# Phase 2: second expert product reads its weights from the resident table; expert-stage work reordered on the engines

A Trainium2 kernel in raw Bass, reviewed for correctness before it was run.

## The reference

~~~python
import numpy as np
import jax
import jax.numpy as jnp
def _softmax(x, axis=-1):
    return jax.nn.softmax(x, axis=axis)
def _gelu(x):
    return jax.nn.gelu(x, approximate=True)
def _silu(x):
    return jax.nn.silu(x)
def _sigmoid(x):
    return jax.nn.sigmoid(x)
def _layernorm(x, axis=-1, eps=1e-5):
    m = jnp.mean(x, axis=axis, keepdims=True)
    v = jnp.var(x, axis=axis, keepdims=True)
    return (x - m) / jnp.sqrt(v + eps)
def _scatter_add(tgt, idx, src, axis=0):
    return tgt.at[idx].add(src)
def _segment_sum(src, seg, n):
    return jax.ops.segment_sum(src, seg, n)
kernel_name = 'mk_vit_tower_cls_d1_tok_img256_84b0ac'
def setup_inputs(seed: int = 0):
    np.random.seed(seed)
    _w = jnp.asarray
    def _rec_inputs():
        import jax
        import jax.numpy as jnp
        _rk = jax.random.key(seed)
        x = (-0.000392918 + 0.999932 * jax.random.normal(jax.random.fold_in(_rk, 1), (16, 512, 512, 1), jnp.float32))
        cls_tok = 0.02 * jax.random.normal(jax.random.fold_in(_rk, 5), (1, 1, 256), jnp.float32)
        return x, cls_tok
    x, cls_tok = _rec_inputs()
    def _L0_tok_setup():
        import jax, jax.numpy as jnp
        import numpy as np
        IMG = 512
        P1 = 8
        P0 = 16
        NP1 = (IMG // P1) ** 2
        NP0 = (IMG // P0) ** 2
        D1 = P1 * P1
        D0 = P0 * P0
        def _extract_patches(x, p):
            B, H, W, C = x.shape
            gh, gw = (H // p, W // p)
            x = x.reshape(B, gh, p, gw, p, C).transpose(0, 1, 3, 2, 4, 5)
            return x.reshape(B, gh * gw, p * p * C)
        def _unpatch(flat, p, img):
            B = flat.shape[0]
            e = img // p
            x = flat.reshape(B, e, e, p, p, 1).transpose(0, 1, 3, 2, 4, 5)
            return x.reshape(B, img, img, 1)
        key = jax.random.key(seed)
        k1, k2, k3 = jax.random.split(key, 3)
        return {'x': jax.random.normal(k1, (64, IMG, IMG, 1), dtype=jnp.float32), 'pos_emb': jax.random.normal(k2, (NP1, D1), dtype=jnp.float32) * 0.02, 'dense_w': jax.random.normal(k3, (D0, D0), dtype=jnp.float32) * (1.0 / np.sqrt(D0)), 'dense_b': jnp.zeros((D0,), dtype=jnp.float32)}
    _L0_tok_all = _L0_tok_setup()
    _L0_tok_in = {k: v for k, v in _L0_tok_all.items() if k in ('pos_emb', 'dense_w', 'dense_b', )}
    del _L0_tok_all
    def _L0_attn_setup():
        import jax, jax.numpy as jnp
        import numpy as np
        GAMMA = 0.96875
        ROPE_THETA = 10000.0
        def _rope(x):
            B, S, d = x.shape
            inv_freq = 1.0 / ROPE_THETA ** (jnp.arange(0, d, 2, dtype=jnp.float32) / d)
            angles = jnp.arange(S, dtype=jnp.float32)[:, None] * inv_freq[None, :]
            cos = jnp.cos(angles).astype(x.dtype)
            sin = jnp.sin(angles).astype(x.dtype)
            xs = x.reshape(B, S, d // 2, 2)
            x0, x1 = (xs[..., 0], xs[..., 1])
            out = jnp.stack([x0 * cos - x1 * sin, x1 * cos + x0 * sin], axis=-1)
            return out.reshape(B, S, d)
        def _decay_mask(S, dtype):
            n = jnp.arange(S)[:, None]
            m = jnp.arange(S)[None, :]
            diff = n - m
            D = jnp.exp(jnp.maximum(diff, 0).astype(jnp.float32) * np.log(GAMMA))
            return jnp.where(diff >= 0, D, 0.0).astype(dtype)
        key = jax.random.key(seed)
        k1, k2, k3, k4 = jax.random.split(key, 4)
        H = 256
        X = jax.random.normal(k1, (4, 8192, H), dtype=jnp.float32)
        W_Q = jax.random.normal(k2, (H, H), dtype=jnp.float32) / H
        W_K = jax.random.normal(k3, (H, H), dtype=jnp.float32) / H
        W_V = jax.random.normal(k4, (H, H), dtype=jnp.float32) / H
        return {'X': X, 'W_Q': W_Q, 'W_K': W_K, 'W_V': W_V}
    _L0_attn_all = _L0_attn_setup()
    _L0_attn_in = {k: v for k, v in _L0_attn_all.items() if k in ('W_Q', 'W_K', 'W_V', )}
    del _L0_attn_all
    def _L0_ffn_setup():
        import jax, jax.numpy as jnp
        import numpy as np
        NUM_EXPERTS = 8
        TOP_K = 2
        B, S, D = (8, 8192, 256)
        def _moe(tokens, router_w, w1, b1, w2, b2):
            N = tokens.shape[0]
            E = router_w.shape[0]
            logits = tokens.astype(jnp.float32) @ router_w.astype(jnp.float32).T
            probs = jax.nn.softmax(logits, axis=-1)
            rw, re = jax.lax.top_k(probs, TOP_K)
            if TOP_K > 1:
                rw = rw / jnp.maximum(rw.sum(-1, keepdims=True), 1e-12)
            rw = rw.astype(tokens.dtype)
            combine = jnp.zeros((N, E), tokens.dtype).at[jnp.arange(N)[:, None], re].set(rw)
            out = tokens
            for e in range(E):
                h = jax.nn.gelu(tokens @ w1[e] + b1[e], approximate=False)
                y = h @ w2[e] + b2[e]
                out = out + combine[:, e:e + 1] * y
            return out
        key = jax.random.key(seed)
        ks = jax.random.split(key, 4)
        scale = 1.0 / np.sqrt(D).astype(np.float32)
        return {'input_embeddings': jax.random.normal(ks[0], (B, S, D), jnp.float32), 'router_w': jax.random.normal(ks[1], (NUM_EXPERTS, D), jnp.float32) * scale, 'w1': jax.random.normal(ks[2], (NUM_EXPERTS, D, D), jnp.float32) * scale, 'b1': jnp.zeros((NUM_EXPERTS, D), jnp.float32), 'w2': jax.random.normal(ks[3], (NUM_EXPERTS, D, D), jnp.float32) * scale, 'b2': jnp.zeros((NUM_EXPERTS, D), jnp.float32)}
    _L0_ffn_all = _L0_ffn_setup()
    _L0_ffn_in = {k: v for k, v in _L0_ffn_all.items() if k in ('router_w', 'w1', 'b1', 'w2', 'b2', )}
    del _L0_ffn_all
    return {
        "x": x,
        "cls_tok": cls_tok,
        "L0_tok_pos_emb": _L0_tok_in["pos_emb"],
        "L0_tok_dense_w": _L0_tok_in["dense_w"],
        "L0_tok_dense_b": _L0_tok_in["dense_b"],
        "L0_attn_W_Q": _L0_attn_in["W_Q"],
        "L0_attn_W_K": _L0_attn_in["W_K"],
        "L0_attn_W_V": _L0_attn_in["W_V"],
        "L0_ffn_router_w": _L0_ffn_in["router_w"],
        "L0_ffn_w1": _L0_ffn_in["w1"],
        "L0_ffn_b1": _L0_ffn_in["b1"],
        "L0_ffn_w2": _L0_ffn_in["w2"],
        "L0_ffn_b2": _L0_ffn_in["b2"],
    }
def reference(x, cls_tok, L0_tok_pos_emb, L0_tok_dense_w, L0_tok_dense_b, L0_attn_W_Q, L0_attn_W_K, L0_attn_W_V, L0_ffn_router_w, L0_ffn_w1, L0_ffn_b1, L0_ffn_w2, L0_ffn_b2):
    import jax
    import jax.numpy as jnp
    def _L0_tok_ref(x, pos_emb, dense_w, dense_b):
        import jax, jax.numpy as jnp
        import numpy as np
        IMG = 512
        P1 = 8
        P0 = 16
        NP1 = (IMG // P1) ** 2
        NP0 = (IMG // P0) ** 2
        D1 = P1 * P1
        D0 = P0 * P0
        def _extract_patches(x, p):
            B, H, W, C = x.shape
            gh, gw = (H // p, W // p)
            x = x.reshape(B, gh, p, gw, p, C).transpose(0, 1, 3, 2, 4, 5)
            return x.reshape(B, gh * gw, p * p * C)
        def _unpatch(flat, p, img):
            B = flat.shape[0]
            e = img // p
            x = flat.reshape(B, e, e, p, p, 1).transpose(0, 1, 3, 2, 4, 5)
            return x.reshape(B, img, img, 1)
        flat = _extract_patches(x, P1)
        encoded = flat + pos_emb
        restored_img = _unpatch(encoded, P1, IMG)
        restored = _extract_patches(restored_img, P0)
        return restored @ dense_w + dense_b
    def _L0_attn_ref(X, W_Q, W_K, W_V):
        import jax, jax.numpy as jnp
        import numpy as np
        GAMMA = 0.96875
        ROPE_THETA = 10000.0
        def _rope(x):
            B, S, d = x.shape
            inv_freq = 1.0 / ROPE_THETA ** (jnp.arange(0, d, 2, dtype=jnp.float32) / d)
            angles = jnp.arange(S, dtype=jnp.float32)[:, None] * inv_freq[None, :]
            cos = jnp.cos(angles).astype(x.dtype)
            sin = jnp.sin(angles).astype(x.dtype)
            xs = x.reshape(B, S, d // 2, 2)
            x0, x1 = (xs[..., 0], xs[..., 1])
            out = jnp.stack([x0 * cos - x1 * sin, x1 * cos + x0 * sin], axis=-1)
            return out.reshape(B, S, d)
        def _decay_mask(S, dtype):
            n = jnp.arange(S)[:, None]
            m = jnp.arange(S)[None, :]
            diff = n - m
            D = jnp.exp(jnp.maximum(diff, 0).astype(jnp.float32) * np.log(GAMMA))
            return jnp.where(diff >= 0, D, 0.0).astype(dtype)
        B, S, _ = X.shape
        D = _decay_mask(S, X.dtype)
        Q = _rope(X @ W_Q)
        K = _rope(X @ W_K)
        V = X @ W_V
        ret = jnp.einsum('bqd,bkd->bqk', Q, K) * D[None]
        return ret @ V
    def _L0_ffn_ref(input_embeddings, router_w, w1, b1, w2, b2):
        import jax, jax.numpy as jnp
        import numpy as np
        NUM_EXPERTS = 8
        TOP_K = 2
        B, S, D = (8, 8192, 256)
        def _moe(tokens, router_w, w1, b1, w2, b2):
            N = tokens.shape[0]
            E = router_w.shape[0]
            logits = tokens.astype(jnp.float32) @ router_w.astype(jnp.float32).T
            probs = jax.nn.softmax(logits, axis=-1)
            rw, re = jax.lax.top_k(probs, TOP_K)
            if TOP_K > 1:
                rw = rw / jnp.maximum(rw.sum(-1, keepdims=True), 1e-12)
            rw = rw.astype(tokens.dtype)
            combine = jnp.zeros((N, E), tokens.dtype).at[jnp.arange(N)[:, None], re].set(rw)
            out = tokens
            for e in range(E):
                h = jax.nn.gelu(tokens @ w1[e] + b1[e], approximate=False)
                y = h @ w2[e] + b2[e]
                out = out + combine[:, e:e + 1] * y
            return out
        b, s, d = input_embeddings.shape
        tokens = input_embeddings.reshape(b * s, d)
        return _moe(tokens, router_w, w1, b1, w2, b2).reshape(b, s, d)
    h = _L0_tok_ref(x, L0_tok_pos_emb, L0_tok_dense_w, L0_tok_dense_b)
    h = jnp.concatenate([jnp.broadcast_to(cls_tok, (h.shape[0], 1, h.shape[2])), h], axis=1)
    h = h + _L0_attn_ref(_layernorm(h, axis=-1), L0_attn_W_Q, L0_attn_W_K, L0_attn_W_V)
    h = h + _L0_ffn_ref(_layernorm(h, axis=-1), L0_ffn_router_w, L0_ffn_w1, L0_ffn_b1, L0_ffn_w2, L0_ffn_b2)
    return h
_drawn_inputs = setup_inputs
def setup_inputs(seed=0):
    import zlib
    import numpy as np
    out = dict(_drawn_inputs(seed))
    spreads = {'L0_tok_dense_b': (0.0, 0.1), 'L0_ffn_b1': (0.0, 0.326), 'L0_ffn_b2': (0.0, 0.1)}
    factors = {'cls_tok': 32.355}
    for name, (base, spread) in spreads.items():
        noise = np.random.default_rng([zlib.crc32(name.encode()), seed]).standard_normal(out[name].shape)
        drawn = base * np.exp(spread * noise) if base else spread * noise
        out[name] = jnp.asarray(drawn.astype(out[name].dtype))
    for name, factor in factors.items():
        out[name] = (out[name] * factor).astype(out[name].dtype)
    return out
~~~

## The kernel before

This version passed the check below.

Parts that the change does not touch are left out, as marked.

~~~python
from contextlib import ExitStack
import numpy as np
import concourse.bass as bass
from concourse import mybir
F32 = mybir.dt.float32
F32R = mybir.dt.float32r
U32 = mybir.dt.uint32
I32 = mybir.dt.int32
BF16 = mybir.dt.bfloat16
ALU = mybir.AluOpType
ACT = mybir.ActivationFunctionType
AX = mybir.AxisListType
P = 128
IMG, PATCH = 512, 16
B = 16
D = 256
KC = D // P
S = (IMG // PATCH) ** 2
TILES = 4
W = TILES * P
NJ = S // W
NB = B * NJ
E = 8
GAMMA = 0.96875
DECAY = GAMMA ** P
EPS = 1e-5
TOKENS = B * (S + 1)
REC = D + 16
AT_SHARE, AT_ROW = D, D + E
REGION = TOKENS + W
DUMMY = E
NX = (2 * TOKENS + E * (W - 1)) // W
STEPS = 4
NX = -(-NX // STEPS) * STEPS
MIN_X = -(-2 * TOKENS // W)
MOST = -(-TOKENS // W)
def vit_kernel(nc, x_fm, pos_fm, dense_w, dense_b, cls_rows, wq, wk, wv, router_fm, w1, b1_fm, w2, b2,
               rope, mask, ident, iota, before, rows, cls_row, pad_row, starts, steps, numbers, hi_lo, out):
    assert NX - MOST > 0
    records = nc.dram_tensor("records", [E * REGION + NX * W, REC], F32, kind="Internal").ap()
    top = ExitStack()
    with top:
        def sem(name):
            return top.enter_context(nc.semaphore(name))
# ... lines 45 to 47 left out
        def sb(name, shape, dt=F32):
            return top.enter_context(nc.sbuf_tensor(name, shape, dt))
        pair = [top.enter_context(nc.psum_tensor(f"pair{n}", [P, 2, 512], F32)) for n in range(4)]
        raw = sb("raw", [P, E, 2, KC, D])
        expert_of = sb("expert_of", [P, NX], I32)
        record_of = sb("record_of", [P, NX], I32)
        phase1(nc, sem, wait, pair, raw, expert_of, record_of, records, x_fm, pos_fm, dense_w, dense_b, cls_rows,
               wq, wk, wv, router_fm, w1, w2, rope, mask, ident, iota, before, rows, cls_row, pad_row, starts, steps,
               numbers, out)
        phase2(nc, sem, wait, pair, raw, expert_of, record_of, records, b1_fm, b2, ident, hi_lo, out)
def phase1(nc, sem, wait, pair, raw, expert_of, record_of, records, x_fm, pos_fm, dense_w, dense_b, cls_rows,
           wq, wk, wv, router_fm, w1, w2, rope, mask, ident, iota, before, rows, cls_row, pad_row, starts, steps,
           numbers, out):
    ctx = ExitStack()
    with ctx:
        def sb(name, shape, dt=F32):
            return ctx.enter_context(nc.sbuf_tensor(name, shape, dt))
# ... lines 65 to 180 left out
        LOADS = 20 * 16
        ROUTE = 13
        PLACE = 5
        SCATTERS = 16 * 2 * TILES
# ... lines 185 to 213 left out
        def _(sp):
            for dst, src in ((ident_sb[:, :], ident), (mask_sb[:, :], mask), (iota_sb[:, :], iota),
                             (h0[:, 0, 0, :], cls_rows), (router_sb[:, :, :], router_fm),
                             (dense_sb[:, :, :], dense_w.rearrange("(k p) n -> p k n", p=P)),
# ... lines 218 to 224 left out
                             (rope_sb[:, 0:2, :, :], rope[:, 0:2]), (rope_sb[:, 2:4, :, :], rope[:, 2:4])):
                sp.dma_start(dst, src).then_inc(loaded, 16)
            def load_x(i, j):
                wait(sp, h0_mm, 2 * own(i, j, -2))
                sp.dma_start(x_sb[:, j, :, :], x_fm[bass.ds(NJ * i + j, 1)].rearrange("a p k t -> (a p) k t"))\
                    .then_inc(x_loaded[j], 16)
            def store_r(i, j):
                sp.wait_ge(r_done, both(i, j))
                sp.dma_start(out[bass.ds(i * (S + 1) + 1 + j * W, W)].rearrange("(c p) n -> p c n", p=P),
                             r_sb[:, j, :, :]).then_inc(r_stored[j], 16)
            load_x(0, 0)
# ... lines 236 to 254 left out
            for e in range(E):
                end = nc.values_load(end_of[0:1, e:e + 1], engines=[sp.engine], min_val=e * REGION,
                                     max_val=e * REGION + TOKENS)
                sp.dma_start(records[bass.ds(end, W)].rearrange("(p c) n -> p c n", p=P), pad[:, :, :])\
                    .then_inc(pads_stored, 16)
            sp.wait_ge(pads_stored, 16 * (NX - MIN_X + 1 + E))
# ... lines 261 to 265 left out
        def _(pe):
            def split_product(dst, x, w, x_stationary):
                passes = [(k, a, b) for k in range(KC) for a, b in ((0, 1), (1, 0), (0, 0))]
                for n, (k, a, b) in enumerate(passes):
                    lhs, rhs = (x[a](k), w[b](k)) if x_stationary else (w[b](k), x[a](k))
                    mm = pe.matmul(dst, lhs, rhs, start=(n == 0), stop=(n == len(passes) - 1))
                return mm
            def half_bank(buf, c, width=D):
                return buf[:, c // 2, (c % 2) * D:(c % 2) * D + width]
            def transpose_tiles(src, dst, ready, base, tiles, done):
                for k in range(KC):
                    for c in range(tiles):
                        if k == 0:
                            pe.wait_ge(ready, base + c + 1)
                        mm = pe.transpose(dst[:, k, c * P:(c + 1) * P], src[:, c, k * P:(k + 1) * P], ident_sb[:, :])
                    mm.then_inc(done, 1)
            def project(i, j):
# ... lines 283 to 293 left out
            def qkv(i, j):
# ... lines 295 to 298 left out
                x = (lambda k: a_hi[:, k, :]), (lambda k: a_lo[:, k, :])
                for m, (dst, done) in enumerate(((pair[0], q_mm), (pair[1], k_mm))):
                    if m == 1:
                        wait(pe, z_done, states_through(i, j, -2) + 2 if lives(i, j, -1) else 0)
                    for f in range(KC):
                        w = [lambda k, half=half: half[:, m, k, f * P:(f + 1) * P] for half in (qkv_hi, qkv_lo)]
                        split_product(dst[:, f, :], x, w, False).then_inc(done, 1)
                wait(pe, z_done, states_through(i, j, -1))
                for c in range(TILES):
                    x = [lambda k, half=half: half[:, k, c * P:(c + 1) * P] for half in (a_hi, a_lo)]
                    w = [lambda k, half=half: half[:, 2, k, :] for half in (qkv_hi, qkv_lo)]
                    mm = split_product(half_bank(pair[2], c), x, w, True)
                    if c % 2:
                        mm.then_inc(v_mm, 1)
# ... lines 313 to 326 left out
            def state_steps(i, j):
                pe.wait_ge(p_done, own(i, j))
                pe.wait_ge(placed, both(i, j, -2))
                for c in state_tiles(j):
                    if c % 2 == 0:
                        pe.wait_ge(kt_done, 2 * own(i, j, -1) + 1 + c // 2)
                    for k in range(KC):
                        mm = pe.matmul(pair[1 + c // 2][:, c % 2, k * D:(k + 1) * D],
                                       kt_sb[:, c, k * P:(k + 1) * P], v_sb[:, j, c, :], start=True, stop=True)
                    mm.then_inc(dz_mm, 1)
            def retention(i, j):
                pe.wait_ge(p_done, own(i, j))
                pe.wait_ge(lg_done, both(i, j, -1))
                for c in range(TILES):
                    if c > 0 or j > 0:
                        pe.wait_ge(z_done, states_through(i, j, -1) + c)
                    for k in range(KC):
                        pe.matmul(half_bank(pair[3], c), q_sb[:, j, k, c * P:(c + 1) * P],
                                  z_sb[:, j * TILES + c, k, :], start=(k == 0), stop=False)
                    mm = pe.matmul(half_bank(pair[3], c), p_sb[:, c, :], v_sb[:, j, c, :], start=False, stop=True)
                    if c % 2:
                        mm.then_inc(o_mm, 1)
# ... lines 349 to 361 left out
            def ranks(parts):
                dst = pair[1][:, 1, 0:(TILES + 1) * E]
                pe.matmul(dst[:, 0:TILES * E], before_bf[0:parts, 0, :],
                          taken[0:parts, :, :].rearrange("p c e -> p (c e)"), start=True, stop=False)
                for c in range(TILES - 1):
                    later = TILES - 1 - c
                    pe.matmul(dst[:, (c + 1) * E:TILES * E].rearrange("p (c e) -> p c e", e=E),
                              before_bf[0:parts, 1, :], taken[0:parts, c:c + 1, :].to_broadcast([parts, later, E]),
                              start=False, stop=(c == TILES - 2))
                for c in range(TILES):
                    mm = pe.matmul(dst[:, TILES * E:], before_bf[0:parts, 1, :], taken[0:parts, c, :],
                                   start=(c == 0), stop=(c == TILES - 1))
                mm.then_inc(rank_mm, 1)
# ... lines 375 to 384 left out
            for m in range(3):
                x = [lambda k, half=half: half[:, k, 0:P] for half in (a_hi, a_lo)]
                w = [lambda k, half=half: half[:, m, k, :] for half in (qkv_hi, qkv_lo)]
                mm = split_product(half_bank(pair[2], m), x, w, True)
            mm.then_inc(cls_mm, 1)
            pe.wait_ge(cls_qkv, 3)
            for k in range(KC):
                mm = pe.matmul(pair[3][:, 0, k * D:(k + 1) * D], k0[0:1, k * P:(k + 1) * P], v0[0:1, :],
                               start=True, stop=True)
            mm.then_inc(cls_mm, 1)
            pe.wait_ge(posw_done, 1)
# ... lines 396 to 433 left out
        def _(act):
            def copy_banks(dst, src, need, count, done):
                for m in range(2):
                    act.wait_ge(need, count + m + 1)
                    act.activation(dst(m), src[:, m, :], ACT.Copy).then_inc(done, 1)
            def split_a(i, j):
                wait(act, v_mm, 2 * own(i, j, -1))
# ... lines 441 to 483 left out
        def _(dve):
            def norm(which, src, dst, tiles, turn_no, free):
                for c in range(tiles):
                    ins = dve.bn_stats(stats[which][:, c, :], src[:, c, :])
# ... lines 488 to 495 left out
                for c in range(tiles):
                    dve.tensor_scalar(dst[:, c, :], src[:, c, :], moments[which][:, c, 0:1], rstd[which][:, c:c + 1],
                                      ALU.subtract, ALU.mult).then_inc(normed[which], 1)
            def two_tiles(buf, m):
# ... lines 500 to 514 left out
            def rotate(i, j, m):
                src, mm = ((pair[0], q_mm), (pair[1], k_mm))[m]
                wait(dve, rope_done, 2 * own(i, j, -1) + m)
                dve.wait_ge(mm, 2 * own(i, j))
                for dst, table in ((by_cos, 2 * m), (by_sin, 2 * m + 1)):
                    ins = dve.tensor_tensor(dst[:, :, :], src[:, :, :],
                                            rope_sb[:, table, j:j + 1, :].to_broadcast([P, 2, W]), ALU.mult)
                ins.then_inc(rope_mult, 1)
# ... lines 523 to 554 left out
            def router(tiles, turn_no, j):
                T = slice(0, tiles)
# ... lines 557 to 711 left out
            step(dve.tensor_tensor(past_blocks[:, :, :], past[:, :, :], by_expert(blocks_of, NX), ALU.mult))
            steps_landed()
            step(dve.tensor_reduce(skipped[:, :], past_blocks[:, :, :], AX.X, ALU.add))
            steps_landed()
            step(dve.tensor_tensor(skipped[:, :], numbers_sb[:, :], skipped[:, :], ALU.subtract))
            steps_landed()
            step(dve.tensor_scalar(skipped[:, :], skipped[:, :], float(W), None, ALU.mult))
            steps_landed()
            step(dve.scalar_tensor_tensor(record_f[:, :], expert_f[:, :], float(REGION), skipped[:, :], ALU.mult,
                                          ALU.add))
            step(dve.tensor_scalar(real_expert[:, :], expert_f[:, :], float(E - 1), None, ALU.min))
            steps_landed()
            step(dve.tensor_copy(record_of[:, :], record_f[:, :]))
            step(dve.tensor_copy(expert_of[:, :], real_expert[:, :]))
            steps_landed()
            for j in range(NJ):
                dve.wait_ge(scattered[j], SCATTERS * B)
            dve.wait_ge(cls_scattered, 32)
            dve.sem_inc(tables_done, 1)
        @block.gpsimd
        def _(pool):
            def inverse_deviation(which, tiles, turn_no):
                wait_apart(pool, moments_done[which], turn_no + 1)
                pool.tensor_scalar(var_eps[which][:, 0:tiles], moments[which][:, 0:tiles, 1], EPS, None, ALU.add)\
                    .then_inc(var_done[which], 1)
                pool.wait_ge(var_done[which], turn_no + 1)
                pool.tensor_tensor(rstd[which][:, 0:tiles], var_eps[which][:, 0:tiles], half[:, 0:tiles], ALU.pow)\
                    .then_inc(rstd_done[which], 1)
            def rotate(i, j, m):
                if m == 0:
                    wait(pool, o_mm, 2 * own(i, j, -2))
                    dst = q_sb[:, j, :, :]
                else:
                    wait(pool, kt_mm, 2 * own(i, j, -1))
                    dst = k_sb[:, :, :]
                pool.wait_ge(rope_mult, 2 * own(i, j, -1) + m + 1)
                pool.tensor_tensor(dst[:, 0, :], by_cos[:, 0, :], by_sin[:, 1, :], ALU.subtract)
                pool.tensor_tensor(dst[:, 1, :], by_cos[:, 1, :], by_sin[:, 0, :], ALU.add).then_inc(rope_done, 1)
            def residual(i, j):
                wait(pool, r_stored[j], 16 * i)
                if isinstance(i, int) and i == j == 0:
                    pool.wait_ge(cls_stored, 16)
                pool.wait_ge(normed[1], TILES * own(i, j) + 1)
                pool.tensor_tensor(r_sb[:, j, :, :], h1[:, :, :], rec[:, j, :, 0:D], ALU.add).then_inc(r_done, 1)
            def scatter(i, j):
                wait_apart(pool, row_done, 2 * own(i, j, -1) + 1)
                for c in range(TILES):
                    for n in range(2):
                        pool.indirect_dma_start(records, bass.IndirectOffsetOnAxis(ap=place_of[:, j, n, c:c + 1], axis=0),
                                                rec[:, j, c, :], None).then_inc(scattered[j], 16)
            pool.wait_ge(half_set, 1)
            inverse_deviation(0, 1, 0)
            pool.wait_ge(loaded, LOADS)
            whole = "p m k n -> p (m k n)"
            pool.tensor_scalar(qkv_hi[:, :, :, :].rearrange(whole), qkv_sb[:, :, :, :].rearrange(whole), 1.0, 0.0,
                               ALU.mult, ALU.add).then_inc(split_hi, 1)
            pool.wait_ge(split_hi, 1)
            pool.tensor_tensor(qkv_lo[:, :, :, :].rearrange(whole), qkv_sb[:, :, :, :].rearrange(whole),
                               qkv_hi[:, :, :, :].rearrange(whole).bitcast(F32), ALU.subtract).then_inc(qkv_split, 1)
            inverse_deviation(1, 1, 0)
            pool.wait_ge(normed[1], 1)
            pool.tensor_tensor(r_sb[:, 1, 0, :], h1[:, 0, :], rec[:, 1, 0, 0:D], ALU.add).then_inc(r_done, 1)
            pool.wait_ge(place_steps, PLACE)
            for n in range(2):
                pool.indirect_dma_start(records, bass.IndirectOffsetOnAxis(ap=place_of[0:B, 1, n, 0:1], axis=0),
                                        rec[0:B, 1, 0, :], None).then_inc(cls_scattered, 16)
            inverse_deviation(0, TILES, 1)
            def turn(i, j):
                if lives(i, j, 0):
                    rotate(i, j, 0)
                    rotate(i, j, 1)
                if lives(i, j, -1):
                    inverse_deviation(1, TILES, both(i, j, -2))
                if lives(i, j, 1):
                    inverse_deviation(0, TILES, both(i, j, 0))
                if lives(i, j, -1):
                    residual(image(i, j, -1), parity(j, -1))
                if lives(i, j, -2):
                    scatter(image(i, j, -2), j)
            schedule(pool, turn)
def phase2(nc, sem, wait, pair, raw, expert_of, record_of, records, b1_fm, b2, ident, hi_lo, out):
    ctx = ExitStack()
    with ctx:
        def sb(name, shape, dt=F32):
            return ctx.enter_context(nc.sbuf_tensor(name, shape, dt))
        SIDE = 2 * KC * D
        every = sb("every", [P, E, 2 * SIDE + D], F32R)
        b1_sb = sb("b1_sb", [P, E, KC])
        b2_sb = sb("b2_sb", [2, E, D])
        b2_hi = sb("b2_hi", [2, E, D], F32R)
        b2_lo = sb("b2_lo", [2, E, D])
        b2_top = sb("b2_top", [2, E, D])
        hi_lo_sb = sb("hi_lo_sb", [2, 2])
        ident_sb = sb("ident_p2", [P, P])
        ones_row = sb("ones_row", [2, P], F32R)
        w1_sb = sb("w1_sb", [P, 2, SIDE], F32R)
        w2_sb = sb("w2_sb", [P, 2, SIDE + D], F32R)
        bias = sb("bias", [P, 2, KC])
        share = sb("share", [P, 2, TILES])
        x_in = sb("x_in", [P, STEPS, TILES, REC])
        x_hi = sb("x_hi", [P, KC, W], F32R)
        x_lo = sb("x_lo", [P, KC, W], F32R)
        g = raw[:, 0:2, :, :, :].rearrange("p o k a n -> p o k (a n)")
        y_sb = raw[:, 2:4, :, :, :].rearrange("p o m k n -> p o (m k) n")
        g_hi = sb("g_hi", [P, 2, KC, W], F32R)
        g_lo = sb("g_lo", [P, 2, KC, W], F32R)
        apart = sem("apart_p2")
        small_in, w_hi_done, w_lo_done, b2_steps = sem("small_in"), sem("w_hi_done"), sem("w_lo_done"), sem("b2_steps")
        x_loaded = [sem(f"records_in{n}") for n in range(STEPS)]
        t_mm, x_hi_done, x_lo_done = sem("t_mm"), sem("x_hi_done"), sem("x_lo_done")
        w1_here, w2_here = sem("w1_here"), sem("w2_here")
        h_mm, gelu_done, g_hi_done, g_lo_done = sem("h_mm"), sem("gelu_done"), sem("g_hi_done"), sem("g_lo_done")
        y_mm, y_done = sem("y_mm"), sem("y_done")
        added = [sem(f"added{n}") for n in range(STEPS)]
        ADDS = 16 * TILES
        def own(i, j, d=0):
            return STEPS * i + j + d + 1
        def lives(i, j, d):
            return not isinstance(i, int) or 0 <= STEPS * i + j + d < NX
        def at(i, j, d):
            return i + (j + d) // STEPS, (j + d) % STEPS
        def schedule(eng, turn):
            for j in range(STEPS):
                turn(0, j)
            with eng.Fori(1, NX // STEPS - 1) as i:
                for j in range(STEPS):
                    turn(i, j)
            for j in range(STEPS):
                turn(NX // STEPS - 1, j)
        block = ctx.enter_context(nc.Block())
        @block.sync
        def _(sp):
            def load(i, j):
                wait(sp, added[j], ADDS * i)
                first = nc.values_load(record_of[0:1, bass.ds(STEPS * i + j, 1)], engines=[sp.engine], min_val=0,
                                       max_val=E * REGION + (NX - 1) * W)
                sp.dma_start(x_in[:, j, :, :], records[bass.ds(first, W)].rearrange("(p c) n -> p c n", p=P))\
                    .then_inc(x_loaded[j], 16)
            for j in range(STEPS):
                load(0, j)
                if j == 0:
                    for m in range(2):
                        sp.dma_start(b2_sb[m:m + 1, :, :], b2.unsqueeze(0)).then_inc(small_in, 16)
                    for dst, src in ((hi_lo_sb[:, :], hi_lo), (b1_sb[:, :, :], b1_fm), (ident_sb[:, :], ident)):
                        sp.dma_start(dst, src).then_inc(small_in, 16)
            def turn(i, j):
                if lives(i, j, STEPS):
                    load(*at(i, j, STEPS))
            schedule(sp, turn)
            for j in range(STEPS):
                sp.wait_ge(added[j], ADDS * (NX // STEPS))
        @block.tensor
        def _(pe):
            def transposes(i, j):
                pe.wait_ge(x_loaded[j], 16 * (i + 1))
                wait(pe, x_hi_done, 2 * own(i, j, -1))
                wait(pe, x_lo_done, 2 * own(i, j, -1))
                for k in range(KC):
                    for c in range(TILES):
                        mm = pe.transpose(pair[0][:, k, c * P:(c + 1) * P], x_in[:, j, c, k * P:(k + 1) * P],
                                          ident_sb[:, :])
                    mm.then_inc(t_mm, 1)
            def first(i, j):
                o = j % 2
                pe.wait_ge(x_hi_done, 2 * own(i, j))
                pe.wait_ge(x_lo_done, 2 * own(i, j))
                pe.wait_ge(w1_here, own(i, j))
                wait(pe, gelu_done, 2 * own(i, j, -2))
                w = w1_sb[:, o, :].rearrange("p (h k n) -> p h k n", h=2, k=KC)
                for f in range(KC):
                    n = 0
                    for k in range(KC):
                        for h, x in ((1, x_hi), (0, x_lo), (0, x_hi)):
                            mm = pe.matmul(pair[1 + 2 * o][:, f, :], w[:, h, k, f * P:(f + 1) * P], x[:, k, :],
                                           start=(n == 0), stop=(n == 3 * KC - 1))
                            n += 1
                    mm.then_inc(h_mm, 1)
            def second(i, j):
                o = j % 2
                pe.wait_ge(g_lo_done, own(i, j))
                pe.wait_ge(w2_here, own(i, j))
                wait(pe, y_done, own(i, j, -1))
                w = w2_sb[:, o, 0:SIDE].rearrange("p (h k n) -> p h k n", h=2, k=KC)
                for c in range(TILES):
                    dst = pair[2][:, c // 2, (c % 2) * D:(c % 2) * D + D]
                    pe.matmul(dst, ones_row[:, :], w2_sb[0:2, o, SIDE:SIDE + D], start=True, stop=False)
                    n = 0
                    for k in range(KC):
                        for x, h in ((g_hi, 1), (g_lo, 0), (g_hi, 0)):
                            mm = pe.matmul(dst, x[:, o, k, c * P:(c + 1) * P], w[:, h, k, :], start=False,
                                           stop=(n == 3 * KC - 1))
                            n += 1
                mm.then_inc(y_mm, 1)
            pe.wait_ge(small_in, 16 * 5)
            pe.wait_ge(b2_steps, 6)
            transposes(0, 0)
            first(0, 0)
            transposes(0, 1)
            def turn(i, j):
                if lives(i, j, 1):
                    first(*at(i, j, 1))
                if lives(i, j, 2):
                    transposes(*at(i, j, 2))
                second(i, j)
            schedule(pe, turn)
        @block.scalar
        def _(act):
            def high_x(i, j):
                for k in range(KC):
                    wait(act, h_mm, 2 * own(i, j, -1))
                    act.wait_ge(t_mm, 2 * own(i, j, -1) + k + 1)
                    act.activation(x_hi[:, k, :], pair[0][:, k, :], ACT.Copy).then_inc(x_hi_done, 1)
            def gelu(i, j):
                o = j % 2
                wait(act, g_lo_done, own(i, j, -2))
                act.wait_ge(w1_here, own(i, j))
                for f in range(KC):
                    act.wait_ge(h_mm, 2 * own(i, j, -1) + f + 1)
                    act.activation(g[:, o, f, :], pair[1 + 2 * o][:, f, :], ACT.Gelu, bias=bias[:, o, f:f + 1])\
                        .then_inc(gelu_done, 1)
                wait(act, y_mm, own(i, j, -2))
                act.wait_ge(gelu_done, 2 * own(i, j))
                act.activation(g_hi[:, o, :, :], g[:, o, :, :], ACT.Copy).then_inc(g_hi_done, 1)
            for e in range(E):
                for m in range(2):
                    act.activation(every[:, e, m * SIDE:m * SIDE + KC * D],
                                   raw[:, e, m, :, :].rearrange("p k n -> p (k n)"), ACT.Copy).then_inc(w_hi_done, 1)
            high_x(0, 0)
            gelu(0, 0)
            high_x(0, 1)
            def turn(i, j):
                if lives(i, j, 1):
                    gelu(*at(i, j, 1))
                if lives(i, j, 2):
                    high_x(*at(i, j, 2))
            schedule(act, turn)
        @block.vector
        def _(dve):
            def expert(i, j):
                return nc.values_load(expert_of[0:1, bass.ds(STEPS * i + j, 1)], engines=[dve.engine], min_val=0,
                                      max_val=E - 1)
            def low_x(i, j):
                for k in range(KC):
                    dve.wait_ge(x_hi_done, 2 * own(i, j, -1) + k + 1)
                    dve.tensor_tensor(x_lo[:, k, :], pair[0][:, k, :], x_hi[:, k, :].bitcast(F32), ALU.subtract)\
                        .then_inc(x_lo_done, 1)
            def take_w1(i, j):
                e = expert(i, j)
                wait(dve, gelu_done, 2 * own(i, j, -2))
                dve.sem_inc(apart, 1)
                dve.tensor_copy(w1_sb[:, j % 2, :], every[:, bass.ds(e, 1), 0:SIDE].rearrange("p a n -> p (a n)"))
                dve.tensor_copy(bias[:, j % 2, :], b1_sb[:, bass.ds(e, 1), :].rearrange("p a n -> p (a n)"))\
                    .then_inc(w1_here, 1)
            def take_w2(i, j):
                e = expert(i, j)
                wait(dve, y_mm, own(i, j, -2))
                wait(dve, y_done, own(i, j, -2))
                dve.sem_inc(apart, 1)
                dve.tensor_copy(w2_sb[:, j % 2, :], every[:, bass.ds(e, 1), SIDE:].rearrange("p a n -> p (a n)"))
                dve.tensor_copy(share[:, j % 2, :].unsqueeze(2), x_in[:, j, :, bass.ds(AT_SHARE + e, 1)])\
                    .then_inc(w2_here, 1)
            def low_g(i, j):
                o = j % 2
                dve.wait_ge(g_hi_done, own(i, j))
                dve.tensor_tensor(g_lo[:, o, :, :], g[:, o, :, :], g_hi[:, o, :, :].bitcast(F32), ALU.subtract)\
                    .then_inc(g_lo_done, 1)
            def weigh(i, j):
                dve.wait_ge(w2_here, own(i, j))
                dve.wait_ge(y_mm, own(i, j))
                ii, jj = at(i, j, -2)
                wait(dve, added[jj], ADDS * (ii + 1))
                for c in range(TILES):
                    ins = dve.tensor_scalar(y_sb[:, j % 2, c, :], pair[2][:, c // 2, (c % 2) * D:(c % 2) * D + D],
                                            share[:, j % 2, c:c + 1], None, ALU.mult)
                ins.then_inc(y_done, 1)
            dve.wait_ge(small_in, 16 * 5)
            dve.tensor_copy(b2_hi[:, :, :], b2_sb[:, :, :]).then_inc(b2_steps, 1)
            dve.memset(every[:, :, 2 * SIDE:].bitcast(F32), 0.0).then_inc(b2_steps, 1)
            dve.memset(ones_row[:, :].bitcast(F32), 1.0).then_inc(b2_steps, 1)
            dve.wait_ge(b2_steps, 3)
            dve.tensor_tensor(b2_lo[:, :, :], b2_sb[:, :, :], b2_hi[:, :, :].bitcast(F32), ALU.subtract)\
                .then_inc(b2_steps, 1)
            dve.tensor_scalar(b2_top[:, :, :], b2_hi[:, :, :].bitcast(F32), hi_lo_sb[:, 0:1], None, ALU.mult)\
                .then_inc(b2_steps, 1)
            dve.wait_ge(b2_steps, 5)
            dve.scalar_tensor_tensor(every[0:2, :, 2 * SIDE:], b2_lo[:, :, :], hi_lo_sb[:, 1:2], b2_top[:, :, :],
                                     ALU.mult, ALU.add).then_inc(b2_steps, 1)
            low_x(0, 0)
            for e in range(E):
                for m in range(2):
                    dve.wait_ge(w_hi_done, 2 * e + m + 1)
                    half = m * SIDE + KC * D
                    dve.tensor_tensor(every[:, e, half:half + KC * D], raw[:, e, m, :, :].rearrange("p k n -> p (k n)"),
                                      every[:, e, m * SIDE:half].bitcast(F32), ALU.subtract).then_inc(w_lo_done, 1)
            dve.wait_ge(w_lo_done, 2 * E)
            dve.wait_ge(b2_steps, 6)
            take_w1(0, 0)
            take_w2(0, 0)
            low_g(0, 0)
            low_x(0, 1)
            take_w1(0, 1)
            def turn(i, j):
                if lives(i, j, 1):
                    take_w2(*at(i, j, 1))
                    low_g(*at(i, j, 1))
                if lives(i, j, 2):
                    low_x(*at(i, j, 2))
                    take_w1(*at(i, j, 2))
                weigh(i, j)
            schedule(dve, turn)
        @block.gpsimd
        def _(pool):
            def turn(i, j):
                pool.wait_ge(y_done, own(i, j))
                ii, jj = at(i, j, -1)
                wait(pool, added[jj], ADDS * (ii + 1))
                pool.sem_inc(apart, 1)
                for c in range(TILES):
                    pool.indirect_dma_start(
                        out, bass.IndirectOffsetOnAxis(ap=x_in[:, j, c, AT_ROW:AT_ROW + 1].bitcast(U32), axis=0),
                        y_sb[:, j % 2, c, :], None, compute_op=ALU.add).then_inc(added[j], 16)
            schedule(pool, turn)
_INS = ("x_fm", "pos_fm", "dense_w", "dense_b", "cls_rows", "wq", "wk", "wv", "router_fm", "w1", "b1_fm", "w2",
        "b2", "rope", "mask", "ident", "iota", "before", "rows", "cls_row", "pad_row", "starts", "steps", "numbers",
        "hi_lo")
def _patches(img):
    n, g = img.shape[0], IMG // PATCH
    return img.reshape(n, g, PATCH, g, PATCH).transpose(0, 2, 4, 1, 3).reshape(n, D, S)
def _tables():
    inv_freq = (np.float32(1.0) / np.float32(10000.0) ** (np.arange(0, D, 2, dtype=np.float32) / np.float32(D)))
    angle = (inv_freq[:, None] * np.arange(1, S + 1, dtype=np.float32)[None, :]).astype(np.float64)
    at = np.arange(S) % P
    grow, fall = GAMMA ** (at + 1.0), GAMMA ** (P - 1.0 - at)
    rope = np.stack([np.cos(angle) * grow, np.sin(angle) * grow, np.cos(angle) * fall, np.sin(angle) * fall], axis=1)
    j, i = np.arange(P)[:, None], np.arange(P)[None, :]
    mask = np.where(j <= i, GAMMA ** -float(P), 0.0)
    t = np.arange(P)
    f32 = np.float32
    return {
        "rope": rope.reshape(P, 4, NJ, W).astype(np.float32),
        "mask": mask.astype(np.float32),
        "ident": np.eye(P, dtype=np.float32),
        "iota": np.broadcast_to(np.arange(E, dtype=np.float32), (P, E)),
        "before": np.stack([t[:, None] < t[None, :], np.ones((P, P))], axis=1).astype(f32),
        "rows": (1 + np.arange(NJ)[:, None] * W + np.arange(TILES)[None, :] * P + t[:, None, None]).astype(f32),
        "cls_row": ((t % B) * (S + 1)).astype(f32)[:, None],
        "pad_row": (TOKENS + np.arange(W).reshape(P, TILES)).astype(f32),
        "starts": np.broadcast_to(np.arange(E, dtype=f32) * REGION, (P, E)),
        "steps": np.broadcast_to(np.arange(MOST, dtype=f32) * W, (P, MOST)),
        "numbers": np.broadcast_to(np.arange(NX, dtype=f32), (P, NX)),
        "hi_lo": np.eye(2, dtype=f32),
    }
def kernel(**inputs):
    import numpy as _np
    import concourse.bacc as _bacc
    from concourse import mybir as _mybir
    from concourse.bass_utils import run_bass_kernel_spmd as _run
    a = {k: _np.asarray(v) for k, v in inputs.items()}
    halves = _np.concatenate([_np.arange(0, D, 2), _np.arange(1, D, 2)])
    x = _patches(a["x"].reshape(B, IMG, IMG)).reshape(B, KC, P, NJ, W).transpose(0, 3, 2, 1, 4).reshape(NB, P, KC, W)
    g = IMG // 8
    pos = a["L0_tok_pos_emb"].reshape(g, g, 8, 8).transpose(0, 2, 1, 3).reshape(1, IMG, IMG)
    given = {
        "x_fm": x,
        "pos_fm": _patches(pos)[0].reshape(KC, P, S).transpose(1, 0, 2),
        "dense_w": a["L0_tok_dense_w"],
        "dense_b": _np.broadcast_to(a["L0_tok_dense_b"], (P, D)),
        "cls_rows": _np.broadcast_to(a["cls_tok"].reshape(1, D), (P, D)),
        "wq": a["L0_attn_W_Q"][:, halves],
        "wk": a["L0_attn_W_K"][:, halves],
        "wv": a["L0_attn_W_V"],
        "router_fm": a["L0_ffn_router_w"].T.reshape(KC, P, E).transpose(1, 0, 2),
        "w1": a["L0_ffn_w1"],
        "b1_fm": a["L0_ffn_b1"].reshape(E, KC, P).transpose(2, 0, 1),
        "w2": a["L0_ffn_w2"],
        "b2": a["L0_ffn_b2"],
        **_tables(),
    }
    nc = _bacc.Bacc("TRN2", target_bir_lowering=False, num_devices=1)
    arrays, args = {}, {}
    for name in _INS:
        v = _np.ascontiguousarray(given[name])
        arrays[name] = v
        args[name] = nc.dram_tensor(name, v.shape, _mybir.dt.from_np(v.dtype), kind="ExternalInput").ap()
    out = nc.dram_tensor("out", (TOKENS + W, D), _mybir.dt.float32, kind="ExternalOutput").ap()
    vit_kernel(nc, out=out, **args)
    r = _run(nc, [arrays], core_ids=[0])
    return r.results[0]["out"][:TOKENS].reshape(B, S + 1, D)
~~~

## The change

The change drops the per-block copy of the chosen expert's second weight matrix and bias row into `w2_sb`. TensorE now loads the expert number itself and reads those operands straight out of the resident `every` table, which saves a large VectorE copy per block and the SBUF of the double buffer. The high split of the gelu output becomes its own step, `high_g`, so that ScalarE can split the next block's x first. VectorE's turn is reordered so that the first-layer weights and low x are ready earlier, and of what `take_w2` copied only the share column is still copied per block.

~~~diff
--- before.py
+++ after.py
@@ -804,9 +804,8 @@
         hi_lo_sb = sb("hi_lo_sb", [2, 2])
         ident_sb = sb("ident_p2", [P, P])
         ones_row = sb("ones_row", [2, P], F32R)
         w1_sb = sb("w1_sb", [P, 2, SIDE], F32R)
-        w2_sb = sb("w2_sb", [P, 2, SIDE + D], F32R)
         bias = sb("bias", [P, 2, KC])
         share = sb("share", [P, 2, TILES])
         x_in = sb("x_in", [P, STEPS, TILES, REC])
         x_hi = sb("x_hi", [P, KC, W], F32R)
@@ -818,9 +817,9 @@
         apart = sem("apart_p2")
         small_in, w_hi_done, w_lo_done, b2_steps = sem("small_in"), sem("w_hi_done"), sem("w_lo_done"), sem("b2_steps")
         x_loaded = [sem(f"records_in{n}") for n in range(STEPS)]
         t_mm, x_hi_done, x_lo_done = sem("t_mm"), sem("x_hi_done"), sem("x_lo_done")
-        w1_here, w2_here = sem("w1_here"), sem("w2_here")
+        w1_here, share_here = sem("w1_here"), sem("share_here")
         h_mm, gelu_done, g_hi_done, g_lo_done = sem("h_mm"), sem("gelu_done"), sem("g_hi_done"), sem("g_lo_done")
         y_mm, y_done = sem("y_mm"), sem("y_done")
         added = [sem(f"added{n}") for n in range(STEPS)]
         ADDS = 16 * TILES
@@ -887,24 +886,27 @@
                             n += 1
                     mm.then_inc(h_mm, 1)
             def second(i, j):
                 o = j % 2
+                e = nc.values_load(expert_of[0:1, bass.ds(STEPS * i + j, 1)], engines=[pe.engine], min_val=0,
+                                   max_val=E - 1)
                 pe.wait_ge(g_lo_done, own(i, j))
-                pe.wait_ge(w2_here, own(i, j))
                 wait(pe, y_done, own(i, j, -1))
-                w = w2_sb[:, o, 0:SIDE].rearrange("p (h k n) -> p h k n", h=2, k=KC)
                 for c in range(TILES):
                     dst = pair[2][:, c // 2, (c % 2) * D:(c % 2) * D + D]
-                    pe.matmul(dst, ones_row[:, :], w2_sb[0:2, o, SIDE:SIDE + D], start=True, stop=False)
+                    pe.matmul(dst, ones_row[:, :], every[0:2, bass.ds(e, 1), 2 * SIDE:].rearrange("p a n -> p (a n)"),
+                              start=True, stop=False)
                     n = 0
                     for k in range(KC):
                         for x, h in ((g_hi, 1), (g_lo, 0), (g_hi, 0)):
-                            mm = pe.matmul(dst, x[:, o, k, c * P:(c + 1) * P], w[:, h, k, :], start=False,
-                                           stop=(n == 3 * KC - 1))
+                            part = SIDE + (h * KC + k) * D
+                            w = every[:, bass.ds(e, 1), part:part + D].rearrange("p a n -> p (a n)")
+                            mm = pe.matmul(dst, x[:, o, k, c * P:(c + 1) * P], w, start=False, stop=(n == 3 * KC - 1))
                             n += 1
                 mm.then_inc(y_mm, 1)
             pe.wait_ge(small_in, 16 * 5)
             pe.wait_ge(b2_steps, 6)
+            pe.wait_ge(w_lo_done, 2 * E)
             transposes(0, 0)
             first(0, 0)
             transposes(0, 1)
             def turn(i, j):
@@ -928,8 +930,10 @@
                 for f in range(KC):
                     act.wait_ge(h_mm, 2 * own(i, j, -1) + f + 1)
                     act.activation(g[:, o, f, :], pair[1 + 2 * o][:, f, :], ACT.Gelu, bias=bias[:, o, f:f + 1])\
                         .then_inc(gelu_done, 1)
+            def high_g(i, j):
+                o = j % 2
                 wait(act, y_mm, own(i, j, -2))
                 act.wait_ge(gelu_done, 2 * own(i, j))
                 act.activation(g_hi[:, o, :, :], g[:, o, :, :], ACT.Copy).then_inc(g_hi_done, 1)
             for e in range(E):
@@ -938,13 +942,16 @@
                                    raw[:, e, m, :, :].rearrange("p k n -> p (k n)"), ACT.Copy).then_inc(w_hi_done, 1)
             high_x(0, 0)
             gelu(0, 0)
             high_x(0, 1)
+            high_g(0, 0)
             def turn(i, j):
                 if lives(i, j, 1):
                     gelu(*at(i, j, 1))
                 if lives(i, j, 2):
                     high_x(*at(i, j, 2))
+                if lives(i, j, 1):
+                    high_g(*at(i, j, 1))
             schedule(act, turn)
         @block.vector
         def _(dve):
             def expert(i, j):
@@ -961,23 +968,21 @@
                 dve.sem_inc(apart, 1)
                 dve.tensor_copy(w1_sb[:, j % 2, :], every[:, bass.ds(e, 1), 0:SIDE].rearrange("p a n -> p (a n)"))
                 dve.tensor_copy(bias[:, j % 2, :], b1_sb[:, bass.ds(e, 1), :].rearrange("p a n -> p (a n)"))\
                     .then_inc(w1_here, 1)
-            def take_w2(i, j):
+            def take_share(i, j):
                 e = expert(i, j)
-                wait(dve, y_mm, own(i, j, -2))
                 wait(dve, y_done, own(i, j, -2))
                 dve.sem_inc(apart, 1)
-                dve.tensor_copy(w2_sb[:, j % 2, :], every[:, bass.ds(e, 1), SIDE:].rearrange("p a n -> p (a n)"))
                 dve.tensor_copy(share[:, j % 2, :].unsqueeze(2), x_in[:, j, :, bass.ds(AT_SHARE + e, 1)])\
-                    .then_inc(w2_here, 1)
+                    .then_inc(share_here, 1)
             def low_g(i, j):
                 o = j % 2
                 dve.wait_ge(g_hi_done, own(i, j))
                 dve.tensor_tensor(g_lo[:, o, :, :], g[:, o, :, :], g_hi[:, o, :, :].bitcast(F32), ALU.subtract)\
                     .then_inc(g_lo_done, 1)
             def weigh(i, j):
-                dve.wait_ge(w2_here, own(i, j))
+                dve.wait_ge(share_here, own(i, j))
                 dve.wait_ge(y_mm, own(i, j))
                 ii, jj = at(i, j, -2)
                 wait(dve, added[jj], ADDS * (ii + 1))
                 for c in range(TILES):
@@ -1005,19 +1010,19 @@
                                       every[:, e, m * SIDE:half].bitcast(F32), ALU.subtract).then_inc(w_lo_done, 1)
             dve.wait_ge(w_lo_done, 2 * E)
             dve.wait_ge(b2_steps, 6)
             take_w1(0, 0)
-            take_w2(0, 0)
+            take_share(0, 0)
+            take_w1(0, 1)
+            low_x(0, 1)
             low_g(0, 0)
-            low_x(0, 1)
-            take_w1(0, 1)
             def turn(i, j):
+                if lives(i, j, 2):
+                    take_w1(*at(i, j, 2))
+                    low_x(*at(i, j, 2))
                 if lives(i, j, 1):
-                    take_w2(*at(i, j, 1))
+                    take_share(*at(i, j, 1))
                     low_g(*at(i, j, 1))
-                if lives(i, j, 2):
-                    low_x(*at(i, j, 2))
-                    take_w1(*at(i, j, 2))
                 weigh(i, j)
             schedule(dve, turn)
         @block.gpsimd
         def _(pool):
~~~

## The check

The check is the build for the chip, then a run in the instruction-level simulator with its race detector on. The run must end, and the outputs must be finite and agree with the reference within bounds. The ways it can end:

A. it passes
B. a data race: two accesses to the same memory (SBUF, PSUM or DRAM) that nothing orders, a PSUM bank conflict among them
C. a semaphore race: a wait that different increments can meet, or an increment or clear that is not ordered with a wait and can change what the wait sees
D. deadlock or hang: instructions wait on each other for ever, whether the build finds the cycle, the simulator stops, or the run times out
E. NaN or inf turns up in an output or on the way
F. wrong values: finite, but they differ from the reference by more than the check allows
G. a read of memory that was never written or still holds another tile's data, or an access out of bounds
H. the build refuses the kernel: no space, an operand or instruction that the hardware rules do not allow, or a check of the builder such as low-precision accumulation
I. the chip stops the program with an error

## The review, before the run

**Start of phase 2: least trust.** The change makes TensorE a direct reader of `every`, so it adds a wait before any PE work: `pe.wait_ge(w_lo_done, 2 * E)`, followed by `transposes(0, 0)`. The value 16 is reachable in count, since VectorE's split loop gives E * 2 = 16 increments. The question is what stands ahead of that loop on VectorE.

- VectorE finishes the b2 preparation (`b2_steps` reaches 6), then runs `low_x(0, 0)`, and only then enters `for e in range(E)` with `.then_inc(w_lo_done, 1)`. The diff leaves that `low_x(0, 0)` where it was.
- `low_x(0, 0)` begins with `dve.wait_ge(x_hi_done, 2 * own(i, j, -1) + k + 1)`. With own(0, 0, -1) = 0 and k = 0 it needs `x_hi_done` >= 1.
- `x_hi_done` is raised only by ScalarE's `high_x`. Its first call runs after the 16 weight copies and needs `act.wait_ge(t_mm, ...)` with value 1.
- `t_mm` is raised only by PE's `transposes`. The first call stands behind the new wait for `w_lo_done` = 16.

The cycle is PE on `w_lo_done` (value 0), VectorE on `x_hi_done` (0), and ScalarE on `t_mm` (0). No other instruction increments any of the three. SP can finish its first four record loads and then waits for `added`, and GpSimd waits for `y_done` >= 1. Nothing breaks the cycle.

The old version had no such wait on PE. `transposes(0, 0)` could run first, and `first(0, 0)` was held by `w1_here`, which VectorE raises after its own `dve.wait_ge(w_lo_done, 2 * E)`.

The new wait is also unnecessary. `first(0, 0)` waits for `w1_here`, so every `second` is already ordered after the split. Placing the wait after `transposes(0, 1)`, or moving `low_x(0, 0)` below the split loop, would remove the cycle.

**Steady state, with the prologue set aside.** In turn t the orders are:
- PE: first(t+1), transposes(t+2), second(t).
- ScalarE: gelu(t+1), high_x(t+2), high_g(t+1).
- VectorE: take_w1(t+2), low_x(t+2), take_share(t+1), low_g(t+1), weigh(t).

`first(t+1)` needs `w1_here` = t+2 and low x of t+1, both from the previous turn or the prologue. `high_x(t+2)` needs `h_mm` of first(t+1). `high_g(t+1)` needs `y_mm` = t, given by second(t-1). `second(t)` needs `g_lo_done` = t+1 from the previous turn. No cycle appears here.

**`every`.** The writers are ScalarE's high halves, VectorE's low halves and the b2 rows. All precede PE's reads through `w_lo_done` and `b2_steps`, and nothing writes the table later. The races that `w2_sb` needed `y_mm` for are gone with the buffer.

**`share`.** It has two slots. `take_share` waits for `y_done` of the block two earlier, and `weigh` waits for `share_here`. The `x_in` slot is loaded, by way of the transposes and x_hi/x_lo.

**`g`, `g_hi`, `g_lo`, `raw`.** `gelu` writes `g` over `raw` only after `w1_here`, hence after the split has read `raw`. `g_hi` reuse waits for `y_mm`, and `g` reuse waits for `g_lo_done`. Both are safe.

**PSUM.** `pair[2]` still goes from second(t) to weigh(t), with `wait(pe, y_done, own(i, j, -1))` protecting reuse. `pair[0]`, `pair[1]` and `pair[3]` keep their waits.

**Indexing.** `part = SIDE + (h * KC + k) * D` matches the old "p (h k n)" layout. The bias slice `2 * SIDE:` is D wide on partitions 0:2, as `ones_row` requires. The numerics are the same products in the same order.

**Build.** SBUF use falls. A register-held offset on a matmul's moving operand is new in the code shown, and leaves a small chance of refusal. `expert_of` is already read this way on VectorE.

The stall comes before any changed product runs, so wrong values or a race in the new reads cannot show first.

A 2%, B 1%, C 1%, D 92%, E 0%, F 1%, G 0%, H 3%, I 0%.

Forecast: D.

## The result

The version deadlocked.

~~~text
DeadlockException: Deadlock detected!
simulate(): machine quiescent with 19 timeline(s) still parked — deadlock:
  core 0 I-3133: parked on SemWait { wait: SyncWait { sync_type: semaphore, id: 188, ant_name: Some("added0"), wait_mode: sem_ge_imm, wait_value: Some(64), wait_reg: None }, receive_overhead_ns: 0 }
  core 0 I-3303: parked on SemWait { wait: SyncWait { sync_type: semaphore, id: 171, ant_name: Some("w_lo_done"), wait_mode: sem_ge_imm, wait_value: Some(16), wait_reg: None }, receive_overhead_ns: 12 }
  core 0 I-4568: parked on SemWait { wait: SyncWait { sync_type: semaphore, id: 177, ant_name: Some("t_mm"), wait_mode: sem_ge_imm, wait_value: Some(1), wait_reg: None }, receive_overhead_ns: 8 }
  core 0 I-4570: parked on DeviceAcquire { device: Engine { engine: Activation, component: WAIT_STAGE }, role: OTHER, parts: DeviceParts { mask: 65535, mode: 0 } }
  core 0 I-4572: parked on DeviceAcquire { device: Engine { engine: Activation, component: WAIT_STAGE }, role: OTHER, parts: DeviceParts { mask: 65535, mode: 0 } }
  core 0 I-4810: parked on SemWait { wait: SyncWait { sync_type: semaphore, id: 178, ant_name: Some("x_hi_done"), wait_mode: sem_ge_imm, wait_value: Some(1), wait_reg: None }, receive_overhead_ns: 7 }
  core 0 I-4812: parked on DeviceAcquire { device: Engine { engine: DVE, component: WAIT_STAGE }, role: OTHER, parts: DeviceParts { mask: 65535, mode: 0 } }
  core 0 I-4814: parked on DeviceAcquire { device: Engine { engine: DVE, component: WAIT_STAGE }, role: OTHER, parts: DeviceParts { mask: 65535, mode: 0 } }
  core 0 I-4816: parked on DeviceAcquire { device: Engine { engine: DVE, component: WAIT_STAGE }, role: OTHER, parts: DeviceParts { mask: 65535, mode: 0 } }
  core 0 I-4818: parked on DeviceAcquire { device: Engine { engine: DVE, component: WAIT_STAGE }, role: OTHER, parts: DeviceParts { mask: 65535, mode: 0 } }
  core 0 I-4820: parked on DeviceAcquire { device: Engine { engine: DVE, component: WAIT_STAGE }, role: OTHER, parts: DeviceParts { mask: 65535, mode: 0 } }
  core 0 I-4822: parked on DeviceAcquire { device: Engine { engine: DVE, component: WAIT_STAGE }, role: OTHER, parts: DeviceParts { mask: 65535, mode: 0 } }
  core 0 I-4824: parked on DeviceAcquire { device: Engine { engine: DVE, component: WAIT_STAGE }, role: OTHER, parts: DeviceParts { mask: 65535, mode: 0 } }
  core 0 I-4826: parked on DeviceAcquire { device: Engine { engine: DVE, component: WAIT_STAGE }, role: OTHER, parts: DeviceParts { mask: 65535, mode: 0 } }
  core 0 I-4834: parked on Device
~~~

## The repair

A later version passed the same check. Against the failing version:

~~~diff
--- before.py
+++ after.py
@@ -898,21 +898,21 @@
                     n = 0
                     for k in range(KC):
                         for x, h in ((g_hi, 1), (g_lo, 0), (g_hi, 0)):
                             part = SIDE + (h * KC + k) * D
                             w = every[:, bass.ds(e, 1), part:part + D].rearrange("p a n -> p (a n)")
                             mm = pe.matmul(dst, x[:, o, k, c * P:(c + 1) * P], w, start=False, stop=(n == 3 * KC - 1))
                             n += 1
                 mm.then_inc(y_mm, 1)
             pe.wait_ge(small_in, 16 * 5)
+            transposes(0, 0)
             pe.wait_ge(b2_steps, 6)
             pe.wait_ge(w_lo_done, 2 * E)
-            transposes(0, 0)
             first(0, 0)
             transposes(0, 1)
             def turn(i, j):
                 if lives(i, j, 1):
                     first(*at(i, j, 1))
                 if lives(i, j, 2):
                     transposes(*at(i, j, 2))
                 second(i, j)
             schedule(pe, turn)
~~~

## Why

The fault is the wait that the change put at the head of TensorE's phase 2 program, taken together with an order on VectorE that the change left alone.

The code order on the three engines in the failing version is as follows.

- TensorE: `pe.wait_ge(small_in, 16 * 5)`, `pe.wait_ge(b2_steps, 6)`, `pe.wait_ge(w_lo_done, 2 * E)`, then `transposes(0, 0)`. Only `transposes` raises `t_mm`.
- ScalarE: the 16 weight copies that raise `w_hi_done`, then `high_x(0, 0)`. Only `high_x` raises `x_hi_done`.
- VectorE: the b2 steps, then `low_x(0, 0)`, then the loop whose `tensor_tensor` ends in `.then_inc(w_lo_done, 1)`. Only that loop raises `w_lo_done`.

The values close the ring.

- E is 8, so TensorE needs `w_lo_done` at 16. All 16 increments stand behind `low_x(0, 0)`.
- `low_x(0, 0)` at k = 0 waits for `x_hi_done` at `2 * own(i, j, -1) + k + 1` = 0 + 0 + 1 = 1.
- `high_x(0, 0)` at k = 0 waits for `t_mm` at 1 by the same sum.
- The first increment of `t_mm` stands behind TensorE's own wait for 16.

The message shows these three waits: `w_lo_done` with value 16, `t_mm` with value 1 and `x_hi_done` with value 1. The wait for `added0` at 64 is SP in `load(1, 0)`, reached from turn (0, 0) after the four first loads: `ADDS * i` = 64 * 1. It is a victim, since `added` needs an output block. The Activation and DVE `DeviceAcquire` entries are parked on those engines' wait stages, which fits later instructions queued behind the blocked ones.

In the version before, TensorE had no wait for `w_lo_done`. The transposes ran first, and `first(0, 0)` was held through `w1_here`, which VectorE raises after its own `dve.wait_ge(w_lo_done, 2 * E)`.

The repair moves `transposes(0, 0)` in front of both `pe.wait_ge(b2_steps, 6)` and the `w_lo_done` wait. TensorE now raises `t_mm` to 2 once `small_in` and the first record load have arrived. ScalarE can then raise `x_hi_done`, VectorE finishes `low_x(0, 0)` and its 16 splits, and TensorE's wait is met. This is a cure: the edge from TensorE's wait to the first increments of `t_mm` is gone, and the wait itself still stands before the first read of `every` by a matmul. Keeping `small_in` in front still covers `ident_sb`, which the transposes read.

Passing `b2_steps` is not what breaks the ring. VectorE brings that semaphore to 6 before `low_x(0, 0)` and without waiting on TensorE. Moving the transposes only above the `w_lo_done` wait should therefore be enough (not run).

The rest of the change has no part in the fault. The reads of `every` at a register offset, `high_g`, `take_share` and the new VectorE order are all unchanged in the repaired version, which passed.

The evidence does not show whether the `w_lo_done` wait on TensorE could be dropped altogether. By the code `w1_here` already carries that order, but no such version was run. The printed list of parked timelines is cut off, so not every one of the 19 can be named.

## On a chip

Yes, it would hang on a chip too: three engines would each wait on a semaphore whose increments all stand behind another's wait, and nothing else in the code raises any of them. This rests on the code and on the Trainium skill's "Debugging Trainium Hangs", which lists an unsatisfiable set of semaphore waits as a usual cause of a kernel hang; no chip run is shown.

## The review in hindsight

The review was right. The deciding step was to ask of a reachable count what stands before its increments: "The question is what stands ahead of that loop on VectorE." From there it followed `low_x(0, 0)` to `x_hi_done`, `high_x` to `t_mm`, and `transposes` back to the new wait, and the tool printed the same three semaphores with the same values, 16, 1 and 1. It also predicted SP waiting on `added`.

Of its two remedies, neither is exactly the one taken: the repair kept both the wait and VectorE's order and moved `transposes(0, 0)` up. Its own two stay not run.

"The new wait is also unnecessary" rests on reading alone. The chain through `w1_here` supports it, but no run shows a version without the wait, and the repaired version kept it.

Its small doubt about a register-held offset on the matmul operand was answered by the repair, which keeps those operands and passed.

## What to carry to other kernels

When a new wait is put at the head of an engine's program, find the increments that meet it and list everything the raising engine does before them. If any of that work needs a result that the waiting engine produces only after that wait, directly or through a third engine, the program stops even though the total count is right. Prologues that prime a pipeline deserve this check first, because there the setup on one engine can stand in program order behind work that needs another engine's first products. Place such a wait after the work that others need, where that work does not itself depend on it, and before the first access it protects.
